# A change to a kernel

A Trainium2 kernel in Tile. Each change is traced through the code before it is run; then its result is given, and at the end why.

## The inputs

From the reference program:

~~~python
kernel_name = 'mk_flamingo_gated_d2_seqx_r4_f7f0a2'
~~~

The reference program's inputs, by name, type and shape:

~~~text
x: float32 [8, 256, 256]
ctx_1024: float32 [8, 120, 256]
mask_Bx1x1xS2_ff0: float32 [8, 1, 1, 120]
g_xattn: float32 [2]
g_ffn: float32 [2]
L0_xattn_Wq: float32 [256, 256]
L0_xattn_bq: float32 [256]
L0_xattn_Wk: float32 [256, 256]
L0_xattn_bk: float32 [256]
L0_xattn_Wv: float32 [256, 256]
L0_xattn_bv: float32 [256]
L0_xattn_Wo: float32 [256, 256]
L0_xattn_bo: float32 [256]
L0_ffn_router_w: float32 [256, 8]
L0_ffn_w_gate: float32 [8, 256, 688]
L0_ffn_w_up: float32 [8, 256, 688]
L0_ffn_w_down: float32 [8, 688, 256]
L1_xattn_Wq: float32 [256, 256]
L1_xattn_bq: float32 [256]
L1_xattn_Wk: float32 [256, 256]
L1_xattn_bk: float32 [256]
L1_xattn_Wv: float32 [256, 256]
L1_xattn_bv: float32 [256]
L1_xattn_Wo: float32 [256, 256]
L1_xattn_bo: float32 [256]
L1_ffn_router_w: float32 [8, 256]
L1_ffn_w1_all: float32 [8, 256, 256]
L1_ffn_w2_all: float32 [8, 256, 256]
~~~

## The kernel

This version passes the check below. Parts that the changes do not touch are left out, as marked.

~~~python
from contextlib import ExitStack
import concourse.bass as bass
import concourse.tile as tile
from concourse import mybir
from concourse.bass import ts
from concourse.masks import make_identity
from concourse._compat import with_exitstack
F32 = mybir.dt.float32
BF16 = mybir.dt.bfloat16
F16 = mybir.dt.float16
F32R = mybir.dt.float32r
I32 = mybir.dt.int32
AF = mybir.ActivationFunctionType
ALU = mybir.AluOpType
AX = mybir.AxisListType
PSUM = bass.MemoryType.PSUM
DRAM = bass.MemoryType.DRAM
PE, SP = mybir.EngineType.PE, mybir.EngineType.SP
P = 128
D = 256
NC = D // P
B, S, SK = 8, 256, 120
H, DH = 16, 16
NT = B * S
NTT = NT // P
TB = S // P
GROUPS = ((0, 1), (2, 3), (4, 5), (6,), (7,))
NG = len(GROUPS)
QH = 4
NHG = H // QH
VW = DH + 1
E = 8
# ... lines 33 to 35 left out
BIG = 3.0e38
ROW = D + 4
SX = SW = 2.0 ** 8
NXA = 7
NQS = 4
QSLOT = (0, 1, 2, 3, 0, 1, 2, 0), (0, 1, 2, 3, 0, 1, 2, 3)
KSLOT = (0, 1, 2, 0), (0, 1, 2, 0)
NVA = 3
NXR = 5
KP = 2 * P
MAGIC = float(0x5F3759DF)
CAP = NT + P
NB = (2 * NT + E * (P - 1)) // P
NL = 2 * NT // P
NPB = E + NB - NL
@with_exitstack
def flamingo_block(ctx, tc, x, ctxT, mask, gates, colb, rowb,
                   wq0, wk0, wv0, wo0, r0, wg0, wu0, wd0,
                   wq1, wk1, wv1, wo1, r1, w11, w21, out):
    nc = tc.nc
    const = ctx.enter_context(tc.tile_pool(name="const", bufs=1))
    dram = ctx.enter_context(tc.tile_pool(name="dram", bufs=1, space=DRAM))
    small = ctx.enter_context(tc.tile_pool(name="small", bufs=2))
    def dtile(shape, dt, name):
        return dram.tile(shape, dt, tag=name, name=name)
    xbuf = [dtile([E * CAP + (NB - NL) * P, ROW], F32, f"xbuf{l}") for l in range(2)]
    ybuf = dtile([2 * NT + NPB * P, D], F32, "ybuf")
    xmid = dtile([NT + P, D], F32, "xmid")
# ... lines 64 to 66 left out
    def tiles_of(buf, b):
        return buf[b * S : (b + 1) * S, :].rearrange("(t p) d -> p t d", p=P)
    colb_sb = const.tile([P, 2, 2, NC], F32, tag="colb", name="colb_sb")
    gates_sb = const.tile([P, 4], F32, tag="gates", name="gates_sb")
    ident = const.tile([P, P], F32, tag="ident", name="ident")
    make_identity(nc, ident)
    identb = const.tile([P, P], BF16, tag="identb", name="identb")
    make_identity(nc, identb)
    ones = const.tile([P, P], BF16, tag="ones", name="ones")
    nc.gpsimd.memset(ones, 1.0)
    tri = const.tile([P, P], BF16, tag="tri", name="tri")
    nc.gpsimd.memset(tri, 1.0)
    nc.gpsimd.affine_select(
        out=tri, in_=tri, pattern=[[1, P]], compare_op=ALU.is_gt,
        fill=0.0, base=0, channel_multiplier=-1,
    )
    def counting(pool, shape, pattern, base, mult, name):
        i = pool.tile(shape, I32, tag=name + "_i", name=name + "_i")
        nc.gpsimd.iota(i, pattern=pattern, base=base, channel_multiplier=mult)
        f = pool.tile(shape, F32, tag=name, name=name)
        nc.vector.tensor_copy(f, i)
        return f
    msum = {}
    for l in range(2):
        for g in range(NG + 1):
            msum[l, g] = const.tile([P, E], BF16, tag=f"msum{l}_{g}", name=f"msum{l}_{g}")
    region = counting(const, [P, E], [[CAP // P, E]], 1, 0, "region")
    for l in range(2):
        nc.vector.tensor_copy(msum[l, 0], region)
    ecol = counting(const, [P, E, E], [[1, E], [0, E]], 0, 0, "ecol")
    jcol = counting(const, [P, E, E], [[0, E], [1, E]], 0, 0, "jcol")
    first = const.tile([P, E, E], F32, tag="first", name="first")
    nc.vector.tensor_tensor(first, jcol, ecol, ALU.is_lt)
    upto = const.tile([P, E, E], F32, tag="upto", name="upto")
# ... lines 101 to 105 left out
    tg = const.tile([P, 4], F32, tag="tg", name="tg")
    bq4 = const.tile([P, 2, NC], F32, tag="bq4", name="bq4")
    def weight(pl, src, name, eng):
        w = pl.tile([P, NC, src.shape[1]], F32, tag=name, name=name)
        eng.dma_start(w, src.rearrange("(c p) n -> p c n", p=P))
        return w
    def moments(xs, tag, eng):
        n = len(xs) * TB
        mv = small.tile([P, n, 2], F32, tag=f"mv{tag[0]}", name=f"mv_{tag}", bufs=2)
        v = small.tile([P, n], F32, tag="lnv", name=f"lnv_{tag}")
        w = small.tile([P, n], F32, tag="lnw", name=f"lnw_{tag}")
        r = small.tile([P, n], F32, tag=f"rstd{tag[0]}", name=f"rstd_{tag}", bufs=2)
        u = small.tile([P, n], F32, tag="nwt", name=f"nwt_{tag}")
        def stats(k):
            def do():
                for i in range(TB):
                    st = small.tile([P, 6], F32, tag="st", name=f"st_{tag}_{k}_{i}")
                    nc.vector.bn_stats(st, xs[k][:, i, :])
                    nc.vector.bn_aggr(mv[:, k * TB + i, :], st)
            return do
        def guess():
            eng.tensor_scalar(v, mv[:, :, 1], 1e-5, None, ALU.add)
            eng.tensor_scalar(w, v, -0.5, None, ALU.mult)
            nc.vector.tensor_scalar(r.bitcast(I32), v.bitcast(I32), -0.5, MAGIC, ALU.mult, ALU.add)
        def newton():
            eng.tensor_tensor(u, w, r, ALU.mult)
            eng.tensor_tensor(u, u, r, ALU.mult)
            if eng is nc.vector:
                eng.scalar_tensor_tensor(r, u, 1.5, r, ALU.add, ALU.mult)
            else:
                eng.tensor_scalar(u, u, 1.5, None, ALU.add)
                eng.tensor_tensor(r, r, u, ALU.mult)
        return mv, r, [stats(k) for k in range(len(xs))], [guess, newton, newton, newton]
    QK = 6 * DH
    def attention(l, prepare, source, spread, groups, spare=([], [])):
        KM = QK + 3 if l == 0 else QK
        KT = KM + 3
        with ExitStack() as st:
            def pool(name, bufs, **kw):
                return st.enter_context(
                    tc.tile_pool(name=f"{name}{l}", bufs=bufs, reuse_waits="tile", **kw)
                )
# ... lines 148 to 154 left out
            def stacks(given, tag, which, cols):
                new = [
                    att.tile([P, H, cols], BF16, tag=f"{tag}{i}", name=f"{tag}{l}_{i}")
                    for i in range(max(which) + 1 - len(given))
                ]
                return [(new + given)[i] for i in which]
# ... lines 161 to 164 left out
            if l == 0:
                for b in range(max(QSLOT[0]) + 1):
                    (nc.gpsimd if b else nc.vector).memset(
                        qst[b][QK:KT].rearrange("p h q -> p (h q)").bitcast(F32), ONES)
            for p in range(max(KSLOT[l]) + 1):
                (nc.gpsimd if p else nc.vector).memset(
                    kst[p][QK:KT].rearrange("p h q -> p (h q)").bitcast(F32), ONES)
            xas, mom, tr, qv, probs_, avs, cxs, mxs, nms = {}, {}, {}, {}, {}, {}, {}, {}, {}
            rt = router(l, rw, act, tp, sps)
            plan = []
            def at(when, what, *args):
                plan.append((when, len(plan), lambda: what(*args)))
            def keys(i, p):
                cT, wk = kvsrc[i][:2]
                qv["k", p] = mm.tile([P, NC, 2 * SK], F32, tag="mm", name=f"kps{i}_{p}")
                for c in range(NC):
                    for kc in range(NC):
                        nc.tensor.matmul(
                            qv["k", p][:, c, :], wk[:, kc, ts(c, P)],
                            cT[:, kc, ts(p, 2 * SK)],
                            start=(kc == 0), stop=(kc == NC - 1),
                        )
            def keys_keep(i, p):
                ps = qv.pop(("k", p))
                kr = act.tile([P, NC, S], F32, tag="qr", name=f"kr{i}_{p}", bufs=NQR)
                k4 = kr.rearrange("p c (b k) -> p c b k", k=P)
                for c in range(NC):
                    nc.gpsimd.memset(k4[:, c, :, SK:], 0.0)
                    nc.scalar.activation(
                        k4[:, c, :, :SK], ps[:, c, :].rearrange("p (b k) -> p b k", k=SK),
                        AF.Identity, bias=colb_sb[:, i, 1, c : c + 1],
                    )
                qv["k", p] = kr, act.tile([P, 3, NC, S], BF16, tag="qp", name=f"kp{i}_{p}", bufs=NQR)
            def keys_put(i, p):
                _, kp = qv.pop(("k", p))
                nc.sync.dma_start(
                    kd[i][:, :, ts(p, KP)].rearrange("j (c p) n -> p (j c) n", p=P),
                    kp.rearrange("p j c q -> p (j c) q"),
                )
            def keys_load(i, p):
                k_ = kst[p]
                for r, j in enumerate((0, 1, 2, 0, 1, 0)):
                    nc.sync.dma_start(
                        k_[ts(r, DH)],
                        kd[i][j].rearrange("(h d) n -> d h n", d=DH)[:, :, ts(p, KP)],
                    )
                if i == 0:
                    nc.sync.dma_start(
                        k_[QK:KM], md[:, None, ts(p, KP)].to_broadcast([3, H, KP])
                    )
            vas = {}
            def values(i, b):
                cT, _, wv, bv = kvsrc[i]
                ps = mm.tile([P, 512], F32, tag="mm", name=f"vps{i}_{b}")
                for kc in range(NC):
                    nc.tensor.matmul(
                        ps[:SK, :D], cT[:, kc, ts(b, SK)], wv[:, kc, :],
                        start=(kc == 0), stop=(kc == NC - 1),
                    )
                va = act.tile([SK, H * VW + DH - 1], F32, tag="va", name=f"va{i}_{b}", bufs=NVA)
                nc.gpsimd.memset(va[:, DH : H * VW : VW], 1.0)
                nc.gpsimd.memset(va[:, H * VW :], 0.0)
                vas[b] = ps, va
            def values_keep(i, b):
                ps, va = vas[b]
                nc.vector.tensor_tensor(
                    va[:, : H * VW].rearrange("p (h d) -> p h d", h=H)[:, :, :DH],
                    ps[:SK, :D].rearrange("p (h d) -> p h d", h=H),
                    kvsrc[i][3][:SK].rearrange("p (h d) -> p h d", h=H),
                    ALU.add,
                )
                vas[b] = va
            def norm_load(b):
                xas[b] = source(b, act)
            def norm_stats(g, k):
                if k == 0:
                    eng = nc.vector if g == 0 else nc.gpsimd
                    mom["g", g] = moments([xas[b] for b in groups[g]], f"a{l}_{g}", eng)
                mom["g", g][2][k]()
            def norm_newton(g, j):
                mv, r, _, todo = mom["g", g]
                todo[j]()
                for k, b in enumerate(groups[g]):
                    mom[b] = mv[:, ts(k, TB)], r[:, ts(k, TB)]
            def norm_apply(b):
                mv, r = mom.pop(b)
                tr[b] = act.tile([P, TB, D], F32, tag="xn", name=f"xn{l}_{b}", bufs=1)
                for i in range(TB):
                    nc.vector.tensor_scalar(
                        tr[b][:, i, :], xas[b][:, i, :], mv[:, i, 0:1], r[:, i : i + 1],
                        ALU.subtract, ALU.mult,
                    )
                nc.gpsimd.tensor_tensor(
                    xas[b], xas[b], bo[:, None, :].to_broadcast([P, TB, D]), ALU.add
                )
            def norm_turn(b):
                xn = tr.pop(b)
                tr[b] = tp.tile([P, NC, S], F32, tag="tp", name=f"lnT{l}_{b}")
                for i in range(TB):
                    for c in range(NC):
                        nc.tensor.transpose(tr[b][:, c, ts(i, P)], xn[:, i, ts(c, P)], ident)
            def norm_keep(b):
                xnT = act.tile([P, NC, S], F32, tag="xnT", name=f"xnT{l}_{b}", bufs=2)
                nc.scalar.copy(xnT, tr.pop(b))
                tr[b] = xnT
            def query(b, c):
                if c == 0:
                    qv[b] = mm.tile([P, NC, S], F32, tag="mm", name=f"qps{l}_{b}")
                for kc in range(NC):
                    nc.tensor.matmul(
                        qv[b][:, c, :], wq[:, kc, ts(c, P)], tr[b][:, kc, :],
                        start=(kc == 0), stop=(kc == NC - 1),
                    )
            def query_keep(b):
                ps = qv.pop(b)
                del tr[b]
                qr = act.tile([P, NC, S], F32, tag="qr", name=f"qr{l}_{b}", bufs=NQR)
                for c in range(NC):
                    nc.scalar.activation(
                        qr[:, c, :], ps[:, c, :], AF.Identity,
                        bias=bq4[:, l, c : c + 1], scale=1.0 / DH ** 0.5,
                    )
                qv[b] = qr, act.tile([P, 3, NC, S], BF16, tag="qp", name=f"qp{l}_{b}", bufs=NQR)
            def split(b, j):
                qr, qp = qv[b]
                nc.scalar.copy(qp[:, j], qr)
                nc.gpsimd.tensor_tensor(qr if j == 0 else qp[:, 2], qr, qp[:, j], ALU.subtract)
            def query_put(b):
                _, qp = qv.pop(b)
                nc.sync.dma_start(
                    qd[b % len(qd)].rearrange("j (c p) q -> p (j c) q", p=P),
                    qp.rearrange("p j c q -> p (j c) q"),
                )
            def query_stack(b):
                d_, s_ = qd[b % len(qd)], qst[b]
                for i, j in enumerate((0, 0, 0, 1, 1, 2)):
                    nc.sync.dma_start(s_[ts(i, DH)], d_[j].rearrange("(h d) q -> d h q", d=DH))
            def maxima(b, j):
                t, hg = j // NHG, j % NHG
                if j == 0:
                    mxs[b] = small.tile([P, TB, H], F32, tag="mx", name=f"mx{l}_{b}")
                ps = sps.tile([P, 512], F32, tag="s", name=f"s{l}_{b}_{t}_{hg}")
# ... lines 307 to 317 left out
            def maxima_split(b):
                mx = mxs.pop(b)
                nm = small.tile([P, TB, 3, H], BF16, tag="nm", name=f"nm{l}_{b}")
                nr = small.tile([P, TB, H], F32, tag="nr", name=f"nr{l}_{b}")
                nc.vector.tensor_scalar(nm[:, :, 0, :], mx, -1.0, None, ALU.mult)
                nc.vector.scalar_tensor_tensor(nr, mx, -1.0, nm[:, :, 0, :], ALU.mult, ALU.subtract)
                nc.vector.tensor_copy(nm[:, :, 1, :], nr)
                nc.vector.tensor_tensor(nm[:, :, 2, :], nr, nm[:, :, 1, :], ALU.subtract)
                nms[b] = nm
            def maxima_turn(b):
                nm = nms.pop(b)
                nms[b] = tp.tile([3 * H, S], BF16, tag="tp", name=f"nmp{l}_{b}")
                for t in range(TB):
                    nc.tensor.transpose(
                        nms[b][:, ts(t, P)], nm[:, t].rearrange("p j h -> p (j h)"), identb
                    )
            def maxima_stack(b):
                nt = act.tile([3 * H, S], BF16, tag="nmT", name=f"nmT{l}_{b}", bufs=2)
                nc.scalar.copy(nt, nms.pop(b))
                for j in range(3):
                    nc.sync.dma_start(qst[b][KM + j : KM + j + 1], nt[ts(j, H)])
            def probs(b, n):
                pT = act.tile([SK, 2, S], F32, tag="pT", name=f"pT{l}_{b}_{n}", bufs=4)
                ps = stp.tile([P, 2, S], F32, tag="st", name=f"st{l}_{b}_{n}")
                for j in range(2):
                    h = 2 * n + j
                    nc.tensor.matmul(
                        ps[:, j, :], kst[b // 2][:KT, h, ts(b % 2, P)],
                        qst[b][:KT, h, :], start=True, stop=True,
                    )
                nc.scalar.activation(pT, ps[:SK], AF.Exp)
                probs_[b, n] = pT
            def weigh(b, hg):
                if hg % 2 == 0:
                    avs[b, hg // 2] = avp.tile([P, 2, S], F32, tag="av", name=f"av{l}_{b}_{hg}")
                av = avs[b, hg // 2]
                for j in range(QH):
                    h = hg * QH + j
                    nc.tensor.matmul(
                        av[ts(j, 32), hg % 2, :], vas[b][:, h * VW : h * VW + 32],
                        probs_[b, h // 2][:, j % 2, :], start=True, stop=True,
                    )
            def weigh_keep(b, n):
                a = act.tile([P, 2, S], F32, tag="avs", name=f"avs{l}_{b}_{n}", bufs=3)
                nc.scalar.copy(a, avs.pop((b, n)))
                avs[b, n] = a
            def back(b):
                cxs[b] = [tp.tile([P, H, 32], F32, tag="tp", name=f"bk{l}_{b}_{t}") for t in range(TB)]
                for t in range(TB):
                    for hg in range(NHG):
                        nc.tensor.transpose(
                            cxs[b][t][:, ts(hg, QH), :].rearrange("p h d -> p (h d)"),
                            avs[b, hg // 2][:, hg % 2, ts(t, P)], ident,
                        )
                for n in range(2):
                    del avs[b, n]
            def divide(b):
                cx = act.tile([P, TB, H, DH], F32, tag="cx", name=f"cx{l}_{b}", bufs=1)
                for t in range(TB):
                    pt = cxs[b][t]
                    rd = small.tile([P, H, 1], F32, tag="rd", name=f"rd{l}_{b}_{t}")
                    nc.vector.reciprocal(rd, pt[:, :, DH : DH + 1])
                    nc.vector.tensor_tensor(
                        cx[:, t], pt[:, :, 0:DH], rd.to_broadcast([P, H, DH]), ALU.mult
                    )
                cxs[b] = cx
            def turn(b):
                cx = cxs[b].rearrange("p t h d -> p t (h d)")
                cxs[b] = tp.tile([P, NC, S], F32, tag="tp", name=f"ct{l}_{b}")
                for t in range(TB):
                    for c in range(NC):
                        nc.tensor.transpose(cxs[b][:, c, ts(t, P)], cx[:, t, ts(c, P)], ident)
            def turn_keep(b):
                cxT = act.tile([P, NC, S], F32, tag="xnT", name=f"cxT{l}_{b}", bufs=2)
                nc.scalar.copy(cxT, cxs[b])
                cxs[b] = cxT
            def project(b, i):
                if i == 0:
                    cxs[b] = cxs[b], mm.tile([P, TB, D], F32, tag="mm", name=f"ops{l}_{b}")
                cxT, ps = cxs[b]
                for kc in range(NC):
                    nc.tensor.matmul(
                        ps[:, i, :], cxT[:, kc, ts(i, P)], wo[:, kc, :],
                        start=(kc == 0), stop=(kc == NC - 1),
                    )
            def update(b, i):
                _, ps = cxs[b]
                nc.vector.scalar_tensor_tensor(
                    xas[b][:, i, :], ps[:, i, :], tg[:, l : l + 1], xas[b][:, i, :],
                    ALU.mult, ALU.add,
                )
                if i == TB - 1:
                    del cxs[b]
                    if l == 0:
                        nc.sync.dma_start(tiles_of(xmid, b), xas[b])
            def plan_keys(i, p, o, gap):
                at(o, keys, i, p)
                at(o + gap, keys_keep, i, p)
                for j in range(2):
                    at(o + (2 + j) * gap, split, ("k", p), j)
                at(o + 4 * gap, keys_put, i, p)
# ... lines 419 to 428 left out
            for b in range(B):
# ... lines 430 to 442 left out
                for j in range(2 * NHG):
                    at(o - 11 + j, maxima, b, j)
                at(o - 3.5, maxima_split, b)
                at(o - 3, maxima_turn, b)
                at(o - 2.6, maxima_stack, b)
                for n in range(H // 2):
                    at(o + n - 0.5, probs, b, n)
                for hg in range(NHG):
                    at(o + 2 * hg + 2.2, weigh, b, hg)
                at(o + 4.7, weigh_keep, b, 0)
                at(o + 8.7, weigh_keep, b, 1)
                at(o + 10, back, b)
                at(o + 11, divide, b)
                at(o + 12, turn, b)
                at(o + 12.5, turn_keep, b)
                for i in range(TB):
                    at(o + 13.2 + 0.4 * i, project, b, i)
                    at(o + 14 + 0.3 * i, update, b, i)
                for when, what, *args in rt.steps(b, xas):
                    at(o + when, what, *args)
            for when, what, *args in spread(act):
                at(when, what, *args)
            for _, _, do in sorted(plan, key=lambda e: e[:2]):
                do()
    scats = {0: [], 1: []}
    def free(later, earlier, why):
        for e in earlier:
            tc.declare_no_dep(later.ins, e.ins, reason=why)
    class router:
        def __init__(self, l, rw, act, tps, pss):
            self.l, self.rw, self.act, self.tps, self.pss = l, rw, act, tps, pss
            self.logits, self.xrs, self.mom, self.ps = {}, {}, {}, {}
        def steps(self, b, xas):
            g = [n for n in range(NG) if b in GROUPS[n]][0]
            yield 15, self.stats, g, GROUPS[g].index(b), xas
            if b != GROUPS[g][-1]:
                return
            for j in range(4):
                yield 15.3 + 0.3 * j, self.newton, g, j
            for k, b in enumerate(GROUPS[g]):
                yield 16.5 + 3 * k, self.apply, b, xas
                yield 17 + 3 * k, self.turn, b
                yield 17.6 + 3 * k, self.keep, b
                yield 18.2 + 3 * k, self.score, b
                yield 19 + 3 * k, self.score_keep, b
            for j, step in enumerate(self.choose(g)):
                yield 19.2 + 3 * k + 0.15 * j, step
        def place(self, b):
            g = [n for n in range(NG) if b in GROUPS[n]][0]
            return g, (b - GROUPS[g][0]) * TB, len(GROUPS[g]) * TB
        def stats(self, g, k, xas):
            if k == 0:
                self.mom[g] = moments([xas.get(b) for b in GROUPS[g]], f"f{self.l}_{g}", nc.vector)
            self.mom[g][2][k]()
        def newton(self, g, j):
            self.mom[g][3][j]()
        def apply(self, b, xas):
# ... lines 500 to 503 left out
            xr = self.xrs[b] = self.act.tile(
                [P, TB, ROW], F32, tag="xr", name=f"xr{l}_{b}", bufs=NXR - l
            )
            for i in range(TB):
# ... lines 508 to 510 left out
                )
            nc.gpsimd.tensor_copy(xr[:, :, D], token[l][:, ts(b, TB)])
        def turn(self, b):
            self.ps[b] = self.tps.tile([P, NC, S], F32, tag="tp", name=f"fT{self.l}_{b}")
            for i in range(TB):
                for c in range(NC):
                    nc.tensor.transpose(
                        self.ps[b][:, c, ts(i, P)], self.xrs[b][:, i, ts(c, P)], ident
                    )
        def keep(self, b):
            xnT = self.act.tile([P, NC, S], F32, tag="xnT", name=f"xfT{self.l}_{b}", bufs=2)
            nc.scalar.copy(xnT, self.ps[b])
            self.ps[b] = xnT
        def score(self, b):
            xnT = self.ps[b]
            ps = self.pss.tile([P, 512], F32, tag="s", name=f"rps{self.l}_{b}")
            for i in range(TB):
                for kc in range(NC):
                    nc.tensor.matmul(
                        ps[:, ts(i, E)], xnT[:, kc, ts(i, P)], self.rw[:, kc, :],
                        start=(kc == 0), stop=(kc == NC - 1),
                    )
            self.ps[b] = ps
        def score_keep(self, b):
            g, i0, n = self.place(b)
            if i0 == 0:
                self.logits[g] = small.tile([P, n, E], F32, tag="v", name=f"v{self.l}_{g}")
            nc.vector.tensor_copy(
                self.logits[g][:, i0 : i0 + TB, :].rearrange("p t e -> p (t e)"),
                self.ps.pop(b)[:, : TB * E],
            )
        def choose(self, g):
            l, tag = self.l, f"{self.l}_{g}"
            T = len(GROUPS[g]) * TB
            dve, pool = nc.vector, nc.gpsimd
            todo, t = [], {}
            def add(f, *a, **kw):
                todo.append(lambda: f(*[x() if callable(x) else x for x in a], **kw))
            def s(name, *shape, dt=F32):
                def make():
                    t[name] = small.tile([P, *shape], dt, tag=f"{name}{T}", name=f"{name}{tag}")
                todo.append(make)
            def wide(name):
                return lambda: t[name].to_broadcast([P, T, E])
            def tl(name):
                return lambda: t[name]
            def begin():
                t["v"] = self.logits.pop(g)
                for n in ("m1", "sm", "e2", "den", "c0"):
                    t[n] = small.tile([P, T, 1], F32, tag=n, name=f"{n}{tag}")
                for n in ("cnt", "ex"):
                    t[n] = small.tile([P, T, E], F32, tag=n, name=f"{n}{tag}")
                for n in ("gt", "eq"):
                    t[n] = small.tile([P, T, E, E], F32, tag=n, name=f"{n}{tag}", bufs=1)
                for n in ("oh", "po"):
                    t[n] = small.tile([P, 2, T, E], F32, tag=n, name=f"{n}{tag}")
                t["sel"] = small.tile([P, T, E], F32, tag="sel", name=f"sel{tag}")
                t["mb"] = small.tile([P, T, E], BF16, tag="mb", name=f"mb{tag}")
                t["used"] = small.tile([P, E], F32, tag="used", name=f"used{tag}")
                t["meta"] = small.tile([P, T, 3], F32, tag="meta", name=f"meta{tag}")
                t["rows"] = small.tile([P, 2, T, 1], I32, tag="rows", name=f"rows{tag}")
            def vj():
                return t["v"][:, :, None, :].to_broadcast([P, T, E, E])
            def ve():
                return t["v"][:, :, :, None].to_broadcast([P, T, E, E])
            def col(c):
                return lambda: t["meta"][:, :, c : c + 1]
            def oh(k):
                return lambda: t["oh"][:, k]
            todo.append(begin)
            add(dve.tensor_tensor, tl("gt"), vj, ve, ALU.subtract)
            add(dve.scalar_tensor_tensor, tl("eq"), tl("gt"), 0.0,
                lambda: first[:, None].to_broadcast([P, T, E, E]), ALU.is_equal, ALU.mult)
            add(dve.tensor_reduce, tl("m1"), tl("v"), AX.X, ALU.max)
            add(dve.tensor_tensor, tl("ex"), tl("v"), wide("m1"), ALU.subtract)
            add(nc.scalar.activation, tl("ex"), tl("ex"), AF.Exp)
            add(dve.scalar_tensor_tensor, tl("gt"), tl("gt"), 0.0, tl("eq"), ALU.is_gt, ALU.add)
            add(dve.tensor_reduce, tl("cnt"), tl("gt"), AX.X, ALU.add)
            add(dve.tensor_scalar, tl("mb"), tl("cnt"), 1.5, None, ALU.is_lt)
            for k in range(2):
                add(dve.tensor_scalar, oh(k), tl("cnt"), float(k), None, ALU.is_equal)
            def position():
                t["pos"] = self.pss.tile([P, T, E], F32, tag="s", name=f"pos{tag}")
                ps = t["pos"]
                nc.tensor.matmul(ps, tri, t["mb"], start=True, stop=False)
                for d in range(1, T):
                    nc.tensor.matmul(ps[:, d:], ones, t["mb"][:, : T - d], start=False, stop=False)
                nc.tensor.matmul(
                    ps, ones, msum[l, g][:, None, :].to_broadcast([P, T, E]), start=False, stop=True
                )
            todo.append(position)
            add(dve.tensor_tensor, tl("sel"), oh(1), tl("ex"), ALU.mult)
            add(dve.tensor_reduce, tl("e2"), tl("sel"), AX.X, ALU.add)
            for k in range(2):
                add(dve.tensor_tensor, lambda k=k: t["po"][:, k], oh(k), tl("pos"), ALU.mult)
            def row_numbers():
                with nc.allow_low_precision(reason="whole numbers"):
                    dve.tensor_reduce(t["rows"], t["po"], AX.X, ALU.add)
            todo.append(row_numbers)
            if l == 0:
                add(dve.tensor_reduce, tl("sm"), tl("ex"), AX.X, ALU.add)
                add(dve.scalar_tensor_tensor, tl("den"), tl("sm"), 1e-6, tl("e2"), ALU.mult, ALU.add)
                add(dve.tensor_scalar, tl("den"), tl("den"), 1.0, None, ALU.add)
            else:
                add(dve.tensor_scalar, tl("den"), tl("e2"), 1.0, None, ALU.add)
            add(dve.reciprocal, tl("den"), tl("den"))
            add(dve.tensor_scalar, tl("c0"), tl("den"), tg[:, 2 + l : 3 + l], None, ALU.mult)
            add(dve.tensor_tensor, col(2), tl("e2"), tl("c0"), ALU.mult)
            add(dve.tensor_tensor, col(1), tl("c0"), col(2), ALU.subtract)
            add(dve.tensor_tensor, tl("sel"), oh(0),
                lambda: ecol[:, :, 0][:, None, :].to_broadcast([P, T, E]), ALU.mult)
            add(dve.tensor_reduce, col(0), tl("sel"), AX.X, ALU.add)
            for n, b in enumerate(GROUPS[g]):
                add(pool.tensor_copy, lambda b=b: self.xrs[b][:, :, D + 1 :],
                    lambda n=n: t["meta"][:, ts(n, TB), :])
            for n, b in enumerate(GROUPS[g]):
                for i in range(TB):
                    for k in range(2):
                        todo.append(lambda b=b, n=n, i=i, k=k: self.scatter(
                            self.xrs[b][:, i, :], t["rows"][:, k, n * TB + i, :]))
            add(dve.tensor_reduce, tl("used"),
                lambda: t["oh"].rearrange("p k t e -> p e k t"), AX.XY, ALU.add)
            add(dve.tensor_tensor, msum[l, g + 1], msum[l, g], tl("used"), ALU.add)
            return todo
        def scatter(self, xr, rows):
            s = nc.gpsimd.indirect_dma_start(
                out=xbuf[self.l], out_offset=bass.IndirectOffsetOnAxis(ap=rows, axis=0),
                in_=xr, in_offset=None,
            )
            free(s, scats[self.l], "the rows that two scatters write are different")
            scats[self.l].append(s)
    def layout(l, sc, pool, ptag):
        def s(shape, name, dt=F32):
            return sc.tile(shape, dt, tag=name, name=f"{name}_{l}")
        v = nc.vector
        ps = pool.tile([P, 512], F32, tag=ptag, name=f"cnt{l}")
        nc.tensor.matmul(ps[:, :E], ones, msum[l, NG], start=True, stop=True)
        off, n = s([P, E], "off"), s([P, E], "n")
        v.tensor_copy(off, ps[:, :E])
# ... lines 650 to 655 left out
        nb = s([P, E], "nb")
        v.tensor_reduce(nb, cmp, AX.X, ALU.add)
        ends = s([P, E, E], "ends")
        v.tensor_tensor(ends, upto, nb[:, None, :].to_broadcast([P, E, E]), ALU.mult)
        end = s([P, E], "end")
        v.tensor_reduce(end, ends, AX.X, ALU.add)
        v.scalar_tensor_tensor(off, end, -float(P), off, ALU.mult, ALU.add)
        step = s([P, E], "step")
        v.tensor_tensor(step[:, : E - 1], off[:, 1:], off[:, : E - 1], ALU.subtract)
        nc.gpsimd.memset(step[:, E - 1 :], 0.0)
        past = s([P, NB, E], "past")
        v.tensor_tensor(
            past, bidx[:, :, None].to_broadcast([P, NB, E]),
            end[:, None, :].to_broadcast([P, NB, E]), ALU.is_ge,
        )
        eb, row, tmp = s([P, NB], "eb"), s([P, NB], "row"), s([P, NB, E], "pastn")
        v.tensor_reduce(eb, past, AX.X, ALU.add)
        v.tensor_tensor(tmp, past, step[:, None, :].to_broadcast([P, NB, E]), ALU.mult)
        v.tensor_reduce(row, tmp, AX.X, ALU.add)
        v.scalar_tensor_tensor(row, bidx, float(P), row, ALU.mult, ALU.add)
        live, idle = s([P, NB], "live"), s([P, NB], "idle")
        v.tensor_scalar(live, eb, float(E), None, ALU.is_lt)
        v.tensor_scalar(idle, bidx, float(P), float(E * CAP - NL * P), ALU.mult, ALU.add)
        v.scalar_tensor_tensor(row, row, off[:, 0:1], idle, ALU.add, ALU.subtract)
        v.tensor_tensor(row, row, live, ALU.mult)
        blk_i = s([P, 2, NB], "blk_i", I32)
        v.tensor_tensor(blk_i[:, 1, :], row, idle, ALU.add)
        v.tensor_scalar(eb, eb, float(E - 1), None, ALU.min)
        v.tensor_copy(blk_i[:, 0, :], eb)
        return blk_i, eb
    PASSES = ((0, 0), (1, 0), (0, 1))
    WHY = "computed on the chip within these bounds"
    class blocks:
        def __init__(self, l, blk, wk, tps, mms):
            self.l, (self.blk_i, self.eb), self.wk, self.tps, self.mms = l, blk, wk, tps, mms
            self.done = []
        def tile(self, shape, tag, b, dt=F32, bufs=2):
            return self.wk.tile(shape, dt, tag=tag, name=f"{tag}{self.l}_{b}", bufs=bufs)
        def fetch(self, b):
            r = nc.values_load(
                self.blk_i[0:1, 1, b : b + 1], engines=[SP], min_val=0,
                max_val=E * CAP + (NB - NL - 1) * P, skip_runtime_bounds_check_because=WHY,
            )
            xg = self.tile([P, ROW], "xg", b, bufs=4)
            nc.sync.dma_start(xg, xbuf[self.l][bass.ds(r, P), :])
            return xg
        def expert(self, b, eng):
            return nc.values_load(
                self.blk_i[0:1, 0, b : b + 1], engines=[eng], min_val=0, max_val=E - 1,
                skip_runtime_bounds_check_because=WHY,
            )
        def turn_x(self, b, xg):
            pt = self.tps.tile([P, 512], F32, tag="xt", name=f"xt{self.l}_{b}")
            for c in range(NC):
                nc.tensor.transpose(pt[:, ts(c, P)], xg[:, ts(c, P)], ident)
            k0 = self.tile([P, 1], "k0", b)
            nc.vector.tensor_tensor(k0, xg[:, D + 1 : D + 2], self.eb[:, b : b + 1], ALU.is_equal)
            dest = self.tile([P, 1], "dest", b, I32, bufs=6)
            if self.l == 0:
                nc.vector.tensor_copy(dest, xg[:, D : D + 1])
            else:
                nc.vector.scalar_tensor_tensor(
                    dest, k0, -float(NT), xg[:, D : D + 1], ALU.mult, ALU.add
                )
            cw = self.tile([P, 1], "cw", b, bufs=6)
            nc.vector.scalar_tensor_tensor(
                cw, k0, xg[:, D + 2 : D + 3], xg[:, D + 3 : D + 4], ALU.mult, ALU.add
            )
            xT = self.tile([P, 2, NC, P], "xgT", b, F16 if self.l == 0 else F32R)
            hi, lo = (xT[:, i].rearrange("p c q -> p (c q)") for i in range(2))
            if self.l == 0:
                nc.scalar.activation(hi, pt[:, :D], AF.Copy, scale=SX)
                nc.vector.scalar_tensor_tensor(lo, pt[:, :D], SX, hi, ALU.mult, ALU.subtract)
            else:
                nc.scalar.copy(hi, pt[:, :D])
                nc.vector.tensor_tensor(lo, pt[:, :D], hi.bitcast(F32), ALU.subtract)
            return xT, (dest, cw)
        def turn_h(self, b, h):
            ff = h.shape[1]
            nf = -(-ff // P)
            pt = self.tps.tile([P, 2, 512], F32, tag="ht", name=f"ht{self.l}_{b}", bufs=1)
            pf = pt.rearrange("p a b -> p (a b)")
            for f in range(nf):
                n = min(P, ff - f * P)
                nc.tensor.transpose(pf[:n, ts(f, P)], h[:, f * P : f * P + n], ident)
            hT = self.tile([P, 2, nf * P], "hT", b, F32R)
# ... lines 742 to 748 left out
        def down(self, b, hT, ff, wd, dest):
            nf = -(-ff // P)
            ps = self.mms.tile([P, 512], F32, tag="y", name=f"y{self.l}_{b}")
            for f in range(nf):
                n = min(P, ff - f * P)
                for i, (p, q) in enumerate(PASSES):
                    nc.tensor.matmul(
# ... lines 756 to 758 left out
            yt = self.tile([P, D], "yt", b, bufs=3)
            dest, cw = dest
            nc.scalar.activation(yt, ps[:, :D], AF.Copy, scale=cw)
            if self.l == 0:
                nc.gpsimd.indirect_dma_start(
                    out=xmid, out_offset=bass.IndirectOffsetOnAxis(ap=dest, axis=0),
                    in_=yt, in_offset=None, compute_op=ALU.add,
                )
                return
            s = nc.gpsimd.indirect_dma_start(
                out=ybuf, out_offset=bass.IndirectOffsetOnAxis(ap=dest, axis=0),
                in_=yt, in_offset=None,
            )
            free(s, self.done, "the rows that two scatters write are different")
            self.done.append(s)
    def experts0(wi, between):
        with ExitStack() as st:
            def pool(name, bufs, **kw):
                return st.enter_context(tc.tile_pool(name=name, bufs=bufs, reuse_waits="tile", **kw))
            wk = pool("m0", 1)
            big3 = pool("m0big", 1, space=PSUM)
            tps = pool("m0tps", 2, space=PSUM)
            mms = pool("m0mms", 1, space=PSUM)
            blk_i = layout(0, wk, mms, "y")
            bl = blocks(0, blk_i, wk, tps, mms)
            nfull, rest = FF0 // P, FF0 % P
            def fetch_down(b):
                e = bl.expert(b, SP)
                raw = bl.tile([P, NF0, D], "wdr", b)
                nc.sync.dma_start(
                    raw[:, :nfull, :],
                    wd0[bass.ds(e, 1), : nfull * P, :].rearrange("e (c p) d -> p (e c) d", p=P),
                )
                nc.sync.dma_start(
                    raw[:rest, nfull, :], wd0[bass.ds(e, 1), nfull * P :, :].rearrange("e p d -> (e p) d")
                )
                return raw
            def split_down(b, raw):
                wd = bl.tile([P, 2, NF0, D], "wd", b, F32R)
                for n, a, z in ((P, 0, nfull), (rest, nfull, NF0)):
                    nc.scalar.copy(wd[:n, 0, a:z], raw[:n, a:z])
                    nc.gpsimd.tensor_tensor(
                        wd[:n, 1, a:z], raw[:n, a:z], wd[:n, 0, a:z].bitcast(F32), ALU.subtract
                    )
                return wd
            def hidden(b, xT, e):
                ps = big3.tile([P, 3, 512], F32, tag="h", name=f"h0_{b}")
                for n0 in range(0, 2 * FF0, 512):
                    m = min(512, 2 * FF0 - n0)
                    for kc in range(NC):
                        for i, (p, q) in enumerate(PASSES):
                            nc.tensor.matmul(
                                ps[:, n0 // 512, :m], xT[:, p, kc, :],
                                wi[:, bass.ds(e, 1), q, kc, n0 : n0 + m].rearrange("p e n -> p (e n)"),
                                start=(kc == 0 and i == 0), stop=(kc == NC - 1 and i == 2),
                            )
                pf = ps.rearrange("p a b -> p (a b)")
                sg = bl.tile([P, FF0], "sg", b)
                h = bl.tile([P, FF0], "hh", b)
                nc.scalar.activation(sg, pf[:, :FF0], AF.Silu, scale=1.0 / (SX * SW))
                nc.vector.scalar_tensor_tensor(
                    h, pf[:, FF0 : 2 * FF0], 1.0 / (SX * SW), sg, ALU.mult, ALU.mult
                )
                return h
            xgs, xTs, hs, hTs, dst, raws, wds = {}, {}, {}, {}, {}, {}, {}
            AHEAD = 3
            for b in range(AHEAD):
                xgs[b] = bl.fetch(b)
            for b in range(NB + 2):
                if b == 3:
                    between(wk)
                if b + AHEAD < NB:
                    xgs[b + AHEAD] = bl.fetch(b + AHEAD)
                if b < NB:
                    raws[b] = fetch_down(b)
                if b == 0:
                    xTs[0], dst[0] = bl.turn_x(0, xgs.pop(0))
                if b < NB:
                    hs[b] = hidden(b, xTs.pop(b), bl.expert(b, PE))
                if b + 1 < NB:
                    xTs[b + 1], dst[b + 1] = bl.turn_x(b + 1, xgs.pop(b + 1))
                if 0 <= b - 1 < NB:
                    wds[b - 1] = split_down(b - 1, raws.pop(b - 1))
                    hTs[b - 1] = bl.turn_h(b - 1, hs.pop(b - 1))
                if 0 <= b - 2 < NB:
                    wd = wds.pop(b - 2)
                    bl.down(b - 2, hTs.pop(b - 2), FF0, lambda n, q, f: wd[:n, q, f, :], dst.pop(b - 2))
    def experts1(weights):
        w1, w2 = weights
        with ExitStack() as st:
            def pool(name, bufs, **kw):
                return st.enter_context(tc.tile_pool(name=name, bufs=bufs, reuse_waits="tile", **kw))
            wk = pool("m1", 1)
            big3 = pool("m1big", 2, space=PSUM)
            tps = pool("m1tps", 2, space=PSUM)
            mms = pool("m1mms", 1, space=PSUM)
            blk_i = layout(1, wk, mms, "y")
            bl = blocks(1, blk_i, wk, tps, mms)
            def hidden(b, xT, e):
                ps = big3.tile([P, FF1], F32, tag="h", name=f"h1_{b}")
                for kc in range(NC):
                    for i, (p, q) in enumerate(PASSES):
                        nc.tensor.matmul(
                            ps, xT[:, p, kc, :],
                            w1[:, bass.ds(e, 1), q, kc, :].rearrange("p e n -> p (e n)"),
                            start=(kc == 0 and i == 0), stop=(kc == NC - 1 and i == 2),
                        )
                rl = bl.tile([P, FF1], "sg", b)
                h = bl.tile([P, FF1], "hh", b)
# ... lines 868 to 871 left out
            AHEAD = 3
            for b in range(AHEAD):
                xgs[b] = bl.fetch(b)
            for b in range(NB + 2):
                if b + AHEAD < NB:
                    xgs[b + AHEAD] = bl.fetch(b + AHEAD)
                if b == 0:
                    xTs[0], dst[0] = bl.turn_x(0, xgs.pop(0))
                if b < NB:
                    es[b] = bl.expert(b, PE)
                    hs[b] = hidden(b, xTs.pop(b), es[b])
                if b + 1 < NB:
                    xTs[b + 1], dst[b + 1] = bl.turn_x(b + 1, xgs.pop(b + 1))
                if 0 <= b - 1 < NB:
                    hTs[b - 1] = bl.turn_h(b - 1, hs.pop(b - 1))
                if 0 <= b - 2 < NB:
                    e = es.pop(b - 2)
                    bl.down(
                        b - 2, hTs.pop(b - 2), FF1,
                        lambda n, q, f: w2[:n, bass.ds(e, 1), q, f, :].rearrange("p e n -> p (e n)"),
                        dst.pop(b - 2),
                    )
    NQR = 1
    kvsrc = {}
    def kv_source(i, cT, wk, wv, bv):
        kvsrc[i] = cT, wk, wv, bv
        c4 = ctxT.rearrange("(c p) n -> p c n", p=P)
        nc.sync.dma_start(wk, (wk0, wk1)[i].rearrange("(c p) n -> p c n", p=P))
        nc.sync.dma_start(cT[:, :, ts(0, 2 * SK)], c4[:, :, ts(0, 2 * SK)])
        yield
        nc.sync.dma_start(wv, (wv0, wv1)[i].rearrange("(c p) n -> p c n", p=P))
        nc.sync.dma_start(bv, rowb[2 * i * D : (2 * i + 1) * D].partition_broadcast(P))
        nc.sync.dma_start(cT[:, :, 2 * SK :], c4[:, :, 2 * SK :])
    def load_params(l, pers):
        wq_, wo_, r_ = ((wq0, wo0, r0), (wq1, wo1, r1))[l]
        wq = weight(pers, wq_, f"wq{l}", nc.sync)
        wo = weight(pers, wo_, f"wo{l}", nc.sync)
        rw = weight(pers, r_, f"rw{l}", nc.sync)
        bo = pers.tile([P, D], F32, tag=f"bo{l}", name=f"bo{l}")
        nc.sync.dma_start(bo, rowb[(2 * l + 1) * D : (2 * l + 2) * D].partition_broadcast(P))
        return wq, wo, rw, bo
    params = {}
    ONES = 1.00193786621
    def padding(l, pl):
        pad = pl([P, ROW])
        nc.gpsimd.memset(pad, 0.0)
        nc.gpsimd.memset(pad[:, D + 1 : D + 2], -1.0)
        nc.gpsimd.tensor_copy(pad[:, D : D + 1], padids[l][:, 0:1])
        for rows, k0, k1 in (
            (xbuf[l][: E * CAP].rearrange("(e r) d -> r e d", e=E)[:P], 0, E),
            (xbuf[l][E * CAP :].rearrange("(e r) d -> r e d", r=P), E, NPB),
        ):
            nc.sync.dma_start(rows, pad[:, None, :].to_broadcast([P, k1 - k0, ROW]))
            if l == 1:
                nc.sync.dma_start(rows[:, :, D : D + 1], padids[l][:, k0:k1, None])
    with tc.tile_pool(name="w0", bufs=1) as w0:
        wi = w0.tile([P, E, 2, NC, 2 * FF0], F16, tag="wi", name="wi")
        used = {}
        def carve(e, shape, dt=F32):
            n = 1
            for k in shape[1:]:
                n *= k
            n = n * (2 if dt is BF16 else 4) // 2
            o = used.get(e, 0)
            used[e] = o + n
            v = wi[: shape[0], e].rearrange("p i c n -> p (i c n)")
            assert used[e] <= v.shape[1]
            v = v[:, o : o + n].bitcast(dt)
            return v.rearrange("p (a b) -> p a b", a=shape[1]) if len(shape) == 3 else v
# ... lines 941 to 961 left out
        def source0(b, act):
            xa = act.tile([P, TB, D], F32, tag="xa", name=f"xa0_{b}", bufs=NXA)
            nc.scalar.dma_start(xa, tiles_of(x, b))
            return xa
        items = [(e, m, kc) for e in range(E) for m in range(2) for kc in range(NC)]
        def spread0(pl):
            raws = {}
            def load(e, m, kc):
                raws[e, m, kc] = pl.tile([P, FF0], F32, tag="raw", name=f"raw{e}_{m}_{kc}", bufs=3)
                nc.sync.dma_start(raws[e, m, kc], (wg0, wu0)[m][e, ts(kc, P), :])
            def split(e, m, kc, q):
                hi, lo = (wi[:, e, i, kc, m * FF0 : (m + 1) * FF0] for i in range(2))
                raw = raws[e, m, kc]
                if q == 0:
                    nc.scalar.activation(hi, raw, AF.Copy, scale=SW)
                else:
                    nc.vector.scalar_tensor_tensor(lo, raw, SW, hi, ALU.mult, ALU.subtract)
# ... lines 979 to 985 left out
            def pads():
                w = kvsrc[0][1].rearrange("p c n -> p (c n)")
                padding(0, lambda shape: w[:, :ROW])
                nc.gpsimd.memset(w[:, ROW : ROW + P], 0.0)
                for half in ts(0, P), ts(1, P):
                    nc.sync.dma_start(xmid[NT:, half], w[:, ROW : ROW + P])
            yield 32.0, pads
        attention(0, prepare0, source0, spread0, ((0,), (1, 2), (3, 4), (5, 6), (7,)), spare)
        pers1 = ctx.enter_context(
            tc.tile_pool(name="pers1", bufs=1, side="right", reuse_waits="tile")
        )
        src1 = kv_source(
            1, *(pers1.tile([P, NC, n], F32, tag=t, name=f"{t}1_")
                 for t, n in (("cT", B * SK), ("wk", D), ("wv", D))),
            pers1.tile([P, D], F32, tag="bv", name="bv1_"),
        )
        def between(pl):
            params[1] = load_params(1, pers1)
            for _ in src1:
                pass
            nc.vector.tensor_scalar(params[1][3], params[1][3], tg[:, 1:2], None, ALU.mult)
            padding(1, lambda shape: pl.tile(shape, F32, tag="pad", name="pad1"))
        experts0(wi, between)
    keep = ctx.enter_context(tc.tile_pool(name="keep", bufs=1, reuse_waits="tile"))
    xks = {}
    with tc.tile_pool(name="w1", bufs=1, reuse_waits="tile") as pw1:
        w1 = pw1.tile([P, E, 2, NC, FF1], F32R, tag="w1", name="w1")
        w2 = pw1.tile([P, E, 2, NF1, D], F32R, tag="w2", name="w2")
        def source1(b, act):
            xks[b] = keep.tile([P, TB, D], F32, tag=f"xk{b}", name=f"xk{b}")
            nc.sync.dma_start(xks[b], tiles_of(xmid, b))
            return xks[b]
        def spread1(pl):
            raws = {}
            def load(e, m):
                raws[e, m] = pl.tile([P, 2, D], F32, tag="raw1", name=f"raw1_{e}_{m}", bufs=2)
                nc.sync.dma_start(raws[e, m], (w11, w21)[m][e].rearrange("(c p) n -> p c n", p=P))
            def split(e, m, q):
                w = (w1, w2)[m]
                if q == 0:
                    nc.scalar.copy(w[:, e, 0], raws[e, m])
                else:
                    nc.gpsimd.tensor_tensor(
                        w[:, e, 1], raws[e, m], w[:, e, 0].bitcast(F32), ALU.subtract
                    )
# ... lines 1031 to 1038 left out
    with tc.tile_pool(name="cmb", bufs=1, reuse_waits="tile") as cmb:
        for b in range(B):
            for k in range(2):
                yk = cmb.tile([P, TB, D], F32, tag=f"yk{k}", name=f"yk{b}_{k}", bufs=4)
# ... lines 1043 to 1045 left out
def kernel(**inputs):
# ... lines 1047 to 1050 left out
    def cols(v):
        return v.reshape(NC, P).T
# ... lines 1053 to 1074 left out
    aps = {
        k[3:]: nc.dram_tensor(k, v.shape, mybir.dt.from_np(v.dtype), kind="ExternalInput").ap()
        for k, v in arrays.items()
    }
    out = nc.dram_tensor("out", (NT, D), F32, kind="ExternalOutput").ap()
# ... lines 1080 to 1084 left out
~~~

## The check

Each version is built for the chip and then run in the instruction-level simulator with its race detector on. The run must end, and the outputs must be finite and agree with the reference within bounds. A version can fail by a data race, a semaphore race, a deadlock, NaN or inf, wrong values, a read of memory that it has not written, or a refusal by the build. The simulator fills memory that was never written with NaN and refuses most reads of bytes that still belong to an earlier tile. Tile gives a tile its slot at its first write; tiles of one tag take their slots in the order in which the code first writes them, while other ready work may be reordered; a deadlock over slots is found when the kernel is built.

## Change 1, to the kernel above

~~~diff
--- before.py
+++ after.py
@@ -42,6 +42,7 @@
 KSLOT = (0, 1, 2, 0), (0, 1, 2, 0)
 NVA = 3
 NXR = 5
+WARP = {4: 0.8, 5: 0.65, 6: 0.55, 7: 0.4}
 KP = 2 * P
 MAGIC = float(0x5F3759DF)
 CAP = NT + P
@@ -174,6 +175,8 @@
             plan = []
             def at(when, what, *args):
                 plan.append((when, len(plan), lambda: what(*args)))
+            def late(b, when):
+                return 8 * b + min(when, 9) + max(when - 9, 0) * WARP.get(b, 1.0)
             def keys(i, p):
                 cT, wk = kvsrc[i][:2]
                 qv["k", p] = mm.tile([P, NC, 2 * SK], F32, tag="mm", name=f"kps{i}_{p}")
@@ -449,17 +452,17 @@
                     at(o + n - 0.5, probs, b, n)
                 for hg in range(NHG):
                     at(o + 2 * hg + 2.2, weigh, b, hg)
-                at(o + 4.7, weigh_keep, b, 0)
-                at(o + 8.7, weigh_keep, b, 1)
-                at(o + 10, back, b)
-                at(o + 11, divide, b)
-                at(o + 12, turn, b)
-                at(o + 12.5, turn_keep, b)
+                at(late(b, 4.7), weigh_keep, b, 0)
+                at(late(b, 8.7), weigh_keep, b, 1)
+                at(late(b, 10), back, b)
+                at(late(b, 11), divide, b)
+                at(late(b, 12), turn, b)
+                at(late(b, 12.5), turn_keep, b)
                 for i in range(TB):
-                    at(o + 13.2 + 0.4 * i, project, b, i)
-                    at(o + 14 + 0.3 * i, update, b, i)
+                    at(late(b, 13.2 + 0.4 * i), project, b, i)
+                    at(late(b, 14 + 0.3 * i), update, b, i)
                 for when, what, *args in rt.steps(b, xas):
-                    at(o + when, what, *args)
+                    at(late(b, when), what, *args)
             for when, what, *args in spread(act):
                 at(when, what, *args)
             for _, _, do in sorted(plan, key=lambda e: e[:2]):
@@ -599,6 +602,9 @@
                     ps, ones, msum[l, g][:, None, :].to_broadcast([P, T, E]), start=False, stop=True
                 )
             todo.append(position)
+            add(dve.tensor_reduce, tl("used"),
+                lambda: t["oh"].rearrange("p k t e -> p e k t"), AX.XY, ALU.add)
+            add(dve.tensor_tensor, msum[l, g + 1], msum[l, g], tl("used"), ALU.add)
             add(dve.tensor_tensor, tl("sel"), oh(1), tl("ex"), ALU.mult)
             add(dve.tensor_reduce, tl("e2"), tl("sel"), AX.X, ALU.add)
             for k in range(2):
@@ -628,9 +634,6 @@
                     for k in range(2):
                         todo.append(lambda b=b, n=n, i=i, k=k: self.scatter(
                             self.xrs[b][:, i, :], t["rows"][:, k, n * TB + i, :]))
-            add(dve.tensor_reduce, tl("used"),
-                lambda: t["oh"].rearrange("p k t e -> p e k t"), AX.XY, ALU.add)
-            add(dve.tensor_tensor, msum[l, g + 1], msum[l, g], tl("used"), ALU.add)
             return todo
         def scatter(self, xr, rows):
             s = nc.gpsimd.indirect_dma_start(
@@ -662,7 +665,7 @@
         v.scalar_tensor_tensor(off, end, -float(P), off, ALU.mult, ALU.add)
         step = s([P, E], "step")
         v.tensor_tensor(step[:, : E - 1], off[:, 1:], off[:, : E - 1], ALU.subtract)
-        nc.gpsimd.memset(step[:, E - 1 :], 0.0)
+        v.memset(step[:, E - 1 :], 0.0)
         past = s([P, NB, E], "past")
         v.tensor_tensor(
             past, bidx[:, :, None].to_broadcast([P, NB, E]),
@@ -697,7 +700,7 @@
                 max_val=E * CAP + (NB - NL - 1) * P, skip_runtime_bounds_check_because=WHY,
             )
             xg = self.tile([P, ROW], "xg", b, bufs=4)
-            nc.sync.dma_start(xg, xbuf[self.l][bass.ds(r, P), :])
+            self.fetched = nc.sync.dma_start(xg, xbuf[self.l][bass.ds(r, P), :])
             return xg
         def expert(self, b, eng):
             return nc.values_load(
@@ -709,7 +712,7 @@
             for c in range(NC):
                 nc.tensor.transpose(pt[:, ts(c, P)], xg[:, ts(c, P)], ident)
             k0 = self.tile([P, 1], "k0", b)
-            nc.vector.tensor_tensor(k0, xg[:, D + 1 : D + 2], self.eb[:, b : b + 1], ALU.is_equal)
+            self.turned = nc.vector.tensor_tensor(k0, xg[:, D + 1 : D + 2], self.eb[:, b : b + 1], ALU.is_equal)
             dest = self.tile([P, 1], "dest", b, I32, bufs=6)
             if self.l == 0:
                 nc.vector.tensor_copy(dest, xg[:, D : D + 1])
@@ -825,8 +828,9 @@
             for b in range(AHEAD):
                 xgs[b] = bl.fetch(b)
             for b in range(NB + 2):
-                if b == 3:
-                    between(wk)
+                if b == 4:
+                    with tc.issue_after(bl.fetched.ins), tc.issue_after(bl.turned.ins):
+                        between(wk)
                 if b + AHEAD < NB:
                     xgs[b + AHEAD] = bl.fetch(b + AHEAD)
                 if b < NB:
~~~

### Trace

1. Hunks in order.
 - `WARP`: new table for batches 4 to 7.
 - `late`: new time function inside `attention`.
 - The plan entries from `weigh_keep` to `rt.steps` go through `late`. This moves code order for tags `avs`, `tp`, `cx`, `xnT`, `mm`, `xr`, `s` and the small router tags, in both layers.
 - `used` and `msum[l, g + 1]` move from the end of `choose` to just after `position`.
 - `step[:, E - 1 :]` is zeroed by `v` (Vector) instead of gpsimd.
 - `self.fetched` and `self.turned` keep instruction handles.
 - `between(wk)` moves from b == 3 to b == 4, under two `tc.issue_after` blocks.

2. `late` at b<4. `8 * b + min(when, 9) + max(when - 9, 0) * 1.0` is 8b+when, up to rounding. The line that sets `o` is left out, so equality with `o` cannot be read directly. The neighbouring entries use `o` with an 8-step attention body (`o + n - 0.5`, n to 7; `weigh` to o+8.2), which fits a pitch of 8. Rounding moves a time by about 1e-14, while the smallest gap within one batch is 0.15*0.4 = 0.06. Order inside a batch therefore holds: the function is strictly increasing in `when`, since every factor is positive.

3. Does a `weigh_keep` precede its `weigh`? At 4.7 and 8.7 both stay below 9 and are unscaled; `weigh` hg=1 is at 4.2 and hg=3 at 8.2. `back` at 10 follows. For b=7: back 65.4, divide 65.8, turn 66.2, turn_keep 66.4, project 66.68 and 66.84, update 67.0 and 67.12, stats 67.4. Each producer comes before its consumer.

4. Groups of two. For group 2, `steps(4)` yields only stats, at 41+6*0.8 = 45.8, after update(4,1) at 45.24. `steps(5)` yields the rest with b=5's factor: stats 52.9, newton from 53.1, apply(4) 53.88, apply(5) 55.83, choose from 49+13.2*0.65 = 57.58. The generator's inner `b` shadows only its own name; the caller still passes the outer b to `late`. `moments` takes `xas.get(5)` at 45.8. The load times are left out, but maxima(5) at o-11 = 29 needs batch 5's query, so xas[5] was set before then.

5. Does one group overtake another on `msum`? Position is index 11 of `choose`, and the msum add is now index 13.
 - Group 1: msum at 24+22.2+1.95 = 48.15.
 - Group 2: position 49+14.85*0.65 = 58.65, msum 58.85.
 - Group 3: position 57+11.85*0.55 = 63.52, msum 63.68.
 - Group 4: position 65+11.85*0.4 = 69.74.
 Each `msum[l, g]` is written before its matmul in code, so no unwritten bytes are read. Under the old tail position, group 2's add would fall near index 39, at 61.4, also earlier than 63.52.

6. The moved adds. `used` reads `oh`, whose halves are written at indices 9 and 10, just ahead of `position`. Nothing later writes `oh`; `sel` and `po` only read it. `msum[l, g + 1]` is a const tile with one writer. The sums are the same, and `layout` still reads `msum[l, NG]`.

7. `pos` (tag `s`) now lives from index 11 to 17 instead of 15, because two Vector ops come in front. That span is at most 6*0.15 = 0.9 steps, so at most one `maxima` (one per step) falls inside it for groups 0 and 1. Can its reader wait on a later `s` tile? The `po` multiplies need only `oh` and `pos`, so the slot comes free without any later tile. No cycle.

8. Tag `xnT`, bufs=2. Could three be live in code order, with one's reader waiting on an `mm` slot that a later query precedes? cxT4: 43.8 to 44.68. Router keep(3): 44.6 to 45.2. That is two. cxT5: 51.28 to 51.99; keep(4): 54.59 to 54.98; keep(5): 56.54 to 56.93; cxT6: 58.93 to 59.53; keep(6): 61.73 to 62.06; cxT7: 66.4 to 66.84; keep(7): 68.44. Normalised inputs for batch 7 must be done before maxima(7) begins at 45; their exact times are left out. A third live tile would need a norm in 44.6 to 44.68, while its query, put and stack all still precede 45, which is implausible.

9. Tag `tp`. Router turn(2) 41.0, keep 41.6; back(4) 41.8 takes two tiles, divide 42.6; turn(4) 43.4, keep 43.8; router turn(3) 44.0, keep 44.6; maxima_turn(6) 45, stack 45.4. They are consecutive. Later: back(5) 49.65 with divide 50.3, maxima_turn(7) 53 to 53.4, router turns 54.2 and 56.15, back(6) 57.55. Compression leaves them apart.

10. Tag `xr`, bufs 5 in layer 0 and 4 in layer 1. Group 2's last scatter is index 37: 49+18.75*0.65 = 61.19. apply(6) at 61.13 makes at most two live. apply(7) at 68 comes after group 3's scatters (about 65.25). It fits both layers. `gt` and `eq` (bufs=1): group 3 first writes at 62.7, group 2 last reads `gt` near 58.3. `mvf`, bufs=2: group 2 from 45.8, group 3 from 60.3, after group 2's last apply at 55.83.

11. `wi` is carved into scratch that expert weights overwrite later (`spread0`, partly left out). The warp only moves reads earlier, so a read of carved bytes cannot slip behind the overwrite. `pads` at 32.0 precedes every warped scatter. In each region its rows are the first P, while token positions start at P because `region` has base 1 summed over 128 partitions; they are disjoint.

12. `v.memset(step[:, E - 1 :], 0.0)`: an fp32 SBUF column, legal on Vector, disjoint from `step[:, : E - 1]`. The multiply by `step` follows in code, so Tile gives it the dependency.

13. `between` at b == 4. NB = 5112//128 = 39, so the trip exists. At that point `fetched` is fetch(6) from trip 3 and `turned` is turn_x(4)'s compare. Both exist and belong to SP and Vector. Is there a cycle? fetch(6) needs the `xg` slot of block 2, freed by turn_x(2); turn_x(4) needs xg4 and `eb`. Neither needs `params[1]`, `src1` or `pad`. The traced SP loads and the Vector scale of `bo` queue behind them; the gpsimd pad writes are unaffected. Data dependencies inside `between` remain Tile's, since the added edges only order. `.ins` is the attribute `free` already takes from a returned instruction; nesting two such blocks adds one edge per engine.

14. Does anything read what `between` makes before trip 4? `params[1]`, `kvsrc[1]` and xbuf[1]'s pads belong to layer 1, after `experts0`. Nothing in the printed expert loop reads them.

15. Weighing. No certain fault appears. The riskiest access is group g+1's position matmul reading `msum[l, g]` under the warped schedule; it is closed by the `msum[l, g + 1]` add now right after `position`, at 63.68 against 69.74 for the tightest factor. Residual risk: the hidden value of `o`, hidden norm times, and the handles returned by the two builders. The forecast is a pass.

Verdict before the run: it passes the check (chance of passing: 88 in 100).

### Result

The version passed the check.

## Why change 1 passed

A near version read memory that it had not written, or went out of bounds:

~~~text
RuntimeError: Attempt to read data for sbuf tensor msum0_3_94 (id: 15) accessed memory that's uninitialized
~~~

From that version to this one:

~~~diff
--- before.py
+++ after.py
@@ -43,5 +43,5 @@
 NVA = 3
 NXR = 5
-WARP = 0.6, 0.4, 9.0
+WARP = {4: 0.8, 5: 0.65, 6: 0.55, 7: 0.4}
 KP = 2 * P
 MAGIC = float(0x5F3759DF)
@@ -177,6 +177,5 @@
                 plan.append((when, len(plan), lambda: what(*args)))
             def late(b, when):
-                w = {B - 2: WARP[0], B - 1: WARP[1]}.get(b, 1.0)
-                return 8 * b + (when if when < WARP[2] else WARP[2] + (when - WARP[2]) * w)
+                return 8 * b + min(when, 9) + max(when - 9, 0) * WARP.get(b, 1.0)
             def keys(i, p):
                 cT, wk = kvsrc[i][:2]
@@ -604,4 +603,7 @@
                 )
             todo.append(position)
+            add(dve.tensor_reduce, tl("used"),
+                lambda: t["oh"].rearrange("p k t e -> p e k t"), AX.XY, ALU.add)
+            add(dve.tensor_tensor, msum[l, g + 1], msum[l, g], tl("used"), ALU.add)
             add(dve.tensor_tensor, tl("sel"), oh(1), tl("ex"), ALU.mult)
             add(dve.tensor_reduce, tl("e2"), tl("sel"), AX.X, ALU.add)
@@ -633,7 +635,4 @@
                         todo.append(lambda b=b, n=n, i=i, k=k: self.scatter(
                             self.xrs[b][:, i, :], t["rows"][:, k, n * TB + i, :]))
-            add(dve.tensor_reduce, tl("used"),
-                lambda: t["oh"].rearrange("p k t e -> p e k t"), AX.XY, ALU.add)
-            add(dve.tensor_tensor, msum[l, g + 1], msum[l, g], tl("used"), ALU.add)
             return todo
         def scatter(self, xr, rows):
~~~

The place that could break is the prefix count carried from group to group. Group g's `position` matmul reads `msum[l, g]`, which for g above 0 only group g-1's `msum` addition writes. Tile takes dependencies from code order, so a plan that emits the matmul first gives it nothing to wait on. The message, naming `msum0_3`, shows the outcome; the ordering rule comes from the code and Tile's tracing.

In the near version, batch 5 has factor 1.0 and batch 6 has 0.6. Group 2's add is `choose` index 37 in layer 0, at 62.2 + 5.55 = 67.75, while group 3's `position`, index 11, is at 57 + 11.85*0.6 = 64.11. The matmul is traced first and reads a tile not yet written.

Now `WARP = {4: 0.8, 5: 0.65, 6: 0.55, 7: 0.4}` also pulls group 2 forward. The add, index 13, is at 58.85, before `position` at 63.52. The gradual factors do most of this: the old tail would still give 61.19 with them, whereas the moved add alone under the near factors would give 64.15, still after 64.11 (neither mix run). Moving the add widens the margin from 2.33 to 4.67.

On a chip. No chip run of this version is shown, and a pass in the simulator leaves that open.

The trace in hindsight. The forecast was right. Step 5 decided it, comparing each `msum` write with the next group's `position`.

Step 5 is false in "near index 39, at 61.4": the old tail add is index 37, at 61.19; the conclusion stands.

Step 13 is false in "adds one edge per engine": the block gives an edge from each instruction it traces on that engine.

Step 15 chose group 3 to group 4, margin 6.06; the smallest margin is group 2 to group 3, 58.85 against 63.52, which is 4.67. It credits the moved add, though the factors alone keep order. It is also false in "group g+1's position matmul reading `msum[l, g]`": group g+1's `position` reads `msum[l, g + 1]`, the tile that group g's add writes.

Steps 2, 4, 8 and 11 rested partly on left-out lines (`o`, load and norm times, carving); the pass settles those doubts for the simulator only.

To carry over. When a change rescales the times of a plan that fixes code order, compute for every value carried between groups the time of its last write and of the next group's first read, using each group's own factor.
